# Completion tracking for the double-buffered output stores of the fused conditional transformer block

A Trainium2 kernel in raw Bass, reviewed for correctness before it was run.

## The reference

~~~python
import numpy as np
import jax
import jax.numpy as jnp
def _softmax(x, axis=-1):
    return jax.nn.softmax(x, axis=axis)
def _gelu(x):
    return jax.nn.gelu(x, approximate=True)
def _silu(x):
    return jax.nn.silu(x)
def _sigmoid(x):
    return jax.nn.sigmoid(x)
def _layernorm(x, axis=-1, eps=1e-05):
    m = jnp.mean(x, axis=axis, keepdims=True)
    v = jnp.var(x, axis=axis, keepdims=True)
    return (x - m) / jnp.sqrt(v + eps)
def _scatter_add(tgt, idx, src, axis=0):
    return tgt.at[idx].add(src)
def _segment_sum(src, seg, n):
    return jax.ops.segment_sum(src, seg, n)
kernel_name = 'mk_cond_seq_d1_seqx_r8_b9d908'
def setup_inputs(seed: int=0):
    np.random.seed(seed)
    _w = jnp.asarray
    def _rec_inputs():
        import jax
        import jax.numpy as jnp
        _rk = jax.random.key(seed)
        x = 7.22e-05 + 1 * jax.random.normal(jax.random.fold_in(_rk, 1), (8, 128, 256), jnp.float32)
        _lenS = 128 - jax.random.randint(jax.random.fold_in(_rk, 7), (8,), 0, max(1, 128 // 4) + 1, jnp.int32)
        _lenS2 = 128 - jax.random.randint(jax.random.fold_in(_rk, 8), (8,), 0, max(1, 128 // 4) + 1, jnp.int32)
        cond_2048 = 0.0061147 + 1.02565 * jax.random.normal(jax.random.fold_in(_rk, 11), (8, 256), jnp.float32)
        _validS = jnp.arange(128)[None, :] < _lenS[:, None]
        _validS2 = jnp.arange(128)[None, :] < _lenS2[:, None]
        _causal = jnp.tril(jnp.ones((128, 128), dtype=bool))
        mask_1x1xSxS_ff0 = jnp.where(jnp.ones((1, 1, 128, 128), dtype=bool), 0.0, -1000000000.0).astype(jnp.float32)
        return (x, cond_2048, mask_1x1xSxS_ff0)
    x, cond_2048, mask_1x1xSxS_ff0 = _rec_inputs()
    def _L0_cond_setup():
        import jax, jax.numpy as jnp
        import numpy as np
        B, L, C, H = (2, 256, 256, 16)
        COND = 256
        HID = 4 * C
        LN_EPS = 1e-06
        def _ln(x):
            m = jnp.mean(x, axis=-1, keepdims=True)
            v = jnp.mean((x - m) ** 2, axis=-1, keepdims=True)
            return (x - m) / jnp.sqrt(v + LN_EPS)
        def _gelu_tanh(u):
            c = np.sqrt(2.0 / np.pi).astype(np.float32)
            return 0.5 * u * (1.0 + jnp.tanh(c * (u + 0.044715 * u ** 3)))
        key = jax.random.key(seed)
        ks = jax.random.split(key, 8)
        s = 0.02
        return {'x': jax.random.normal(ks[0], (B, L, C), jnp.float32), 'cond_BD': jax.random.normal(ks[1], (B, COND), jnp.float32), 'attn_bias': jnp.zeros((1, 1, L, L), jnp.float32), 'Wqkv': jax.random.normal(ks[2], (3 * C, C), jnp.float32) * s, 'q_bias': jnp.zeros((C,), jnp.float32), 'v_bias': jnp.zeros((C,), jnp.float32), 'scale_mul_log': jnp.full((1, H, 1, 1), np.log(4.0), jnp.float32), 'Wproj': jax.random.normal(ks[3], (C, C), jnp.float32) * s, 'bproj': jnp.zeros((C,), jnp.float32), 'Wada': jax.random.normal(ks[4], (6 * C, COND), jnp.float32) * s, 'bada': jnp.zeros((6 * C,), jnp.float32), 'Wfc1': jax.random.normal(ks[5], (HID, C), jnp.float32) * s, 'bfc1': jnp.zeros((HID,), jnp.float32), 'Wfc2': jax.random.normal(ks[6], (C, HID), jnp.float32) * s, 'bfc2': jnp.zeros((C,), jnp.float32)}
    _L0_cond_all = _L0_cond_setup()
    _L0_cond_in = {k: v for k, v in _L0_cond_all.items() if k in ('Wqkv', 'q_bias', 'v_bias', 'scale_mul_log', 'Wproj', 'bproj', 'Wada', 'bada', 'Wfc1', 'bfc1', 'Wfc2', 'bfc2')}
    del _L0_cond_all
    return {'x': x, 'cond_2048': cond_2048, 'mask_1x1xSxS_ff0': mask_1x1xSxS_ff0, 'L0_cond_Wqkv': _L0_cond_in['Wqkv'], 'L0_cond_q_bias': _L0_cond_in['q_bias'], 'L0_cond_v_bias': _L0_cond_in['v_bias'], 'L0_cond_scale_mul_log': _L0_cond_in['scale_mul_log'], 'L0_cond_Wproj': _L0_cond_in['Wproj'], 'L0_cond_bproj': _L0_cond_in['bproj'], 'L0_cond_Wada': _L0_cond_in['Wada'], 'L0_cond_bada': _L0_cond_in['bada'], 'L0_cond_Wfc1': _L0_cond_in['Wfc1'], 'L0_cond_bfc1': _L0_cond_in['bfc1'], 'L0_cond_Wfc2': _L0_cond_in['Wfc2'], 'L0_cond_bfc2': _L0_cond_in['bfc2']}
def reference(x, cond_2048, mask_1x1xSxS_ff0, L0_cond_Wqkv, L0_cond_q_bias, L0_cond_v_bias, L0_cond_scale_mul_log, L0_cond_Wproj, L0_cond_bproj, L0_cond_Wada, L0_cond_bada, L0_cond_Wfc1, L0_cond_bfc1, L0_cond_Wfc2, L0_cond_bfc2):
    import jax
    import jax.numpy as jnp
    def _L0_cond_ref(x, cond_BD, attn_bias, Wqkv, q_bias, v_bias, scale_mul_log, Wproj, bproj, Wada, bada, Wfc1, bfc1, Wfc2, bfc2):
        import jax, jax.numpy as jnp
        import numpy as np
        B, L, C, H = (2, 256, 256, 16)
        COND = 256
        HID = 4 * C
        LN_EPS = 1e-06
        def _ln(x):
            m = jnp.mean(x, axis=-1, keepdims=True)
            v = jnp.mean((x - m) ** 2, axis=-1, keepdims=True)
            return (x - m) / jnp.sqrt(v + LN_EPS)
        def _gelu_tanh(u):
            c = np.sqrt(2.0 / np.pi).astype(np.float32)
            return 0.5 * u * (1.0 + jnp.tanh(c * (u + 0.044715 * u ** 3)))
        Bs, Lx, Cx = x.shape
        D = Cx // H
        ada = (jax.nn.silu(cond_BD) @ Wada.T + bada).reshape(Bs, 1, 6, Cx)
        gamma1, gamma2, scale1, scale2, shift1, shift2 = [ada[:, :, i, :] for i in range(6)]
        def attn(xin):
            qkv_bias = jnp.concatenate([q_bias, jnp.zeros_like(q_bias), v_bias])
            qkv = (xin @ Wqkv.T + qkv_bias).reshape(Bs, Lx, 3, H, D)
            qkv = jnp.transpose(qkv, (2, 0, 3, 1, 4))
            q, k, v = (qkv[0], qkv[1], qkv[2])
            sm = jnp.exp(jnp.minimum(scale_mul_log, jnp.log(jnp.float32(100.0))))
            qn = q / jnp.maximum(jnp.linalg.norm(q, axis=-1, keepdims=True), 1e-12) * sm
            kn = k / jnp.maximum(jnp.linalg.norm(k, axis=-1, keepdims=True), 1e-12)
            scores = jnp.einsum('bhqd,bhkd->bhqk', qn, kn) + attn_bias
            p = jax.nn.softmax(scores, axis=-1)
            o = jnp.einsum('bhqk,bhkd->bhqd', p, v)
            o = jnp.transpose(o, (0, 2, 1, 3)).reshape(Bs, Lx, Cx)
            return o @ Wproj.T + bproj
        x = x + attn(_ln(x) * (scale1 + 1.0) + shift1) * gamma1
        h = _gelu_tanh((_ln(x) * (scale2 + 1.0) + shift2) @ Wfc1.T + bfc1)
        x = x + (h @ Wfc2.T + bfc2) * gamma2
        return x
    x = _L0_cond_ref(x, cond_2048, mask_1x1xSxS_ff0, L0_cond_Wqkv, L0_cond_q_bias, L0_cond_v_bias, L0_cond_scale_mul_log, L0_cond_Wproj, L0_cond_bproj, L0_cond_Wada, L0_cond_bada, L0_cond_Wfc1, L0_cond_bfc1, L0_cond_Wfc2, L0_cond_bfc2)
    return x
_drawn_inputs = setup_inputs
def setup_inputs(seed=0):
    import zlib
    import numpy as np
    out = dict(_drawn_inputs(seed))
    spreads = {'L0_cond_q_bias': (0.0, 0.8),
     'L0_cond_v_bias': (0.0, 0.8),
     'L0_cond_scale_mul_log': (1.3862943649291992, 0.6),
     'L0_cond_bproj': (0.0, 0.371),
     'L0_cond_bada': (0.0, 0.415),
     'L0_cond_bfc1': (0.0, 0.8),
     'L0_cond_bfc2': (0.0, 0.374)}
    factors = {'L0_cond_Wqkv': 8.0, 'L0_cond_Wproj': 6.122}
    for name, (base, spread) in spreads.items():
        noise = np.random.default_rng([zlib.crc32(name.encode()), seed]).standard_normal(out[name].shape)
        drawn = base * np.exp(spread * noise) if base else spread * noise
        out[name] = jnp.asarray(drawn.astype(out[name].dtype))
    for name, factor in factors.items():
        out[name] = (out[name] * factor).astype(out[name].dtype)
    return out
~~~

## The kernel before

This version failed with a semaphore race:

~~~text
SemaphoreRace: DVE (I-1603) waits for semaphore $112 out_done >= 16, which can be met by SP (I-65) (incremented it to 16) and also by SP (I-67) (incremented it to 32): on hardware the wait may pass after either.
~~~

~~~python
from contextlib import ExitStack
import numpy as np
import concourse.bass as bass
from concourse import mybir
F32 = mybir.dt.float32
F16 = mybir.dt.float16
BF16 = mybir.dt.bfloat16
I32 = mybir.dt.int32
ALU = mybir.AluOpType
ACT = mybir.ActivationFunctionType
AX = mybir.AxisListType
P = 128
B, S, C, H = 8, 128, 256, 16
D = C // H
HID = 4 * C
KC = C // P
KH = HID // P
NPAIR = B // 2
TP = 2 * S
UH = 4
UB = H // UH
UP = 2 * UB
NU = B * UB
NPART = 4
VW = 3 * D + 1
LN_EPS = 1e-6
NORM_EPS = 1e-12
LOG_MAX = float(np.log(np.float32(100.0)))
F32_MAX = 3.4e38
RSQRT_MAGIC = 1597463007.0
NEWTON = 3
SMALL = {}
_at = 0
for _name, _n in (("cond", KC * B), ("bada", 12), ("bproj", KC), ("bfc1", KH), ("bfc2", KC), ("log_scale", H),
                  ("mask", S), ("ident", P), ("qk_bias", C), ("v_bias", C)):
    SMALL[_name] = (_at, _at + _n)
    _at += _n
SMALL_N = _at
S1, SH1, G1, S2, SH2, G2 = (KC * i for i in range(6))
ADA_ORDER = (2, 4, 0, 3, 5, 1)
def heads_of(n):
    u = n % UB
    return [8 * (u // 2) + 2 * i + u % 2 for i in range(UH)]
def plan():
    def project(p):
        a, b = 2 * p, 2 * p + 1
        return [[("norm1", p), ("h1", a)], [("qkv", a)], [("h1", b)], [("qkv", b), ("qk_norm", p)], [],
                [("stack", a)], [("flip", a), ("stack", b)], [("flip", b)]]
    def mlp(p):
        return [[("proj", p)], [("back", p)], [("norm2", p), ("h2", p)],
                [("fc1", (p, 0))], [("fc1", (p, 1)), ("fc1", (p, 2)), ("fc2", (p, 0))],
                [("fc1", (p, 3)), ("fc2", (p, 1)), ("fc1", (p, 4)), ("fc2", (p, 2))],
                [("fc1", (p, 5)), ("fc2", (p, 3)), ("fc1", (p, 6)), ("fc2", (p, 4))],
                [("fc1", (p, 7)), ("fc2", (p, 5)), ("fc2", (p, 6)), ("fc2", (p, 7)), ("out", p)]]
    steps = [("stats1", 0), ("ada", 0), ("stats1", 1), ("ada", 1)]
    for part in project(0):
        steps += part
    steps += [("stats1", 2), ("stats1", 3), ("scores", 0)]
    for n in range(NU):
        p, j = divmod(n, UP)
        if n + 1 < NU:
            steps.append(("scores", n + 1))
        if p > 0 and j > 0:
            steps += mlp(p - 1)[j]
        steps.append(("probs", n))
        if n > 0:
            steps.append(("values", n - 1))
            if n % UB == 0:
                steps.append(("gather", n // UB - 1))
        if p > 0 and j == 0:
            steps += mlp(p - 1)[j]
        if p + 1 < NPAIR:
            steps += project(p + 1)[j]
    steps += [("values", NU - 1), ("gather", B - 1)]
    for part in mlp(NPAIR - 1):
        steps += part
    return steps
SCHEDULE = plan()
def block_kernel(nc: bass.Bass, x_tok, x_T, small, w_ada, w_qkv, w_proj, w_fc1, w_fc2, out):
    with ExitStack() as ctx:
        def sb(name, shape, dt=F32):
            return ctx.enter_context(nc.sbuf_tensor(name, shape, dt))
        def bank(name):
            return ctx.enter_context(nc.psum_tensor(name, [P, 512], F32))
        def sem(name):
            return ctx.enter_context(nc.semaphore(name))
        ps_misc = bank("ps_misc")
        ps_qk = bank("ps_qk")
        ps_s = [bank("ps_s0"), bank("ps_s1")]
        ps_pT = bank("ps_pT")
        ps_o = bank("ps_o")
        ps_f1 = bank("ps_f1")
        ps_f2 = bank("ps_f2")
        sm = sb("sm", [P, SMALL_N])
        wada = sb("wada", [P, 12, KC, P])
        wqkv = sb("wqkv", [P, KC, 3 * C])
        wproj = sb("wproj", [P, KC, C])
        wfc1 = sb("wfc1", [P, KC, HID])
        wfc2 = sb("wfc2", [P, KH, C])
        def par(name):
            a, b = SMALL[name]
            return sm[:, a:b]
        cond = par("cond").rearrange("p (k b) -> p k b", k=KC)
        bada, bproj, bfc1, bfc2 = par("bada"), par("bproj"), par("bfc1"), par("bfc2")
        mask, ident = par("mask"), par("ident")
        ident16 = sb("ident16", [P, P], F16)
        bias_qk = sb("bias_qk", [P, 2 * C])
        silu_e = sb("silu_e", [P, KC, B])
        silu_r = sb("silu_r", [P, KC, B])
        silu = sb("silu", [P, KC, B])
        ada = sb("ada", [P, 12, B])
        g1b = sb("g1b", [P, KC, B])
        g2b = sb("g2b", [P, KC, B])
        scale_h = sb("scale_h", [P, H])
        log_c = sb("log_c", [P, H])
        xn = sb("xn", [P, B, C])
        xT = sb("xT", [P, KC, B * S])
        st6 = sb("st6", [P, 2, B, 6])
        mv = sb("mv", [P, 2, B, 2])
        rstd = sb("rstd", [P, 2, B])
        ln_a = sb("ln_a", [P, 2, B])
        ln_t = sb("ln_t", [P, 2, B])
        h1T = sb("h1T", [P, 2, KC, S])
        qk = sb("qk", [P, 4, 2, H, D])
        qk_sq = sb("qk_sq", [P, 2, 2 * H, D])
        ss = sb("ss", [P, B, 2 * H])
        qk_y = sb("qk_y", [P, B, 2 * H])
        qk_t = sb("qk_t", [P, B, 2 * H])
        v_sb = sb("v_sb", [P, 2, H, D])
        v_mid = sb("v_mid", [P, 2, H, D])
        v3 = sb("v3", [P, 4, H, VW], BF16)
        stack = sb("stack", [P, 2, 2, H, NPART, D], F16)
        qT = sb("qT", [P, 4, 8, S], F16)
        kT = sb("kT", [P, 4, 8, S], F16)
        nmax = sb("nmax", [P, 2, UH])
        e = sb("e", [P, 2, UH, S])
        pT_hi = sb("pT_hi", [P, 2, UH, S], F16)
        pT_lo = sb("pT_lo", [P, 2, UH, S], F16)
        o_sum = sb("o_sum", [P, 2, 8, D])
        o_rec = sb("o_rec", [P, 2, 8])
        o = sb("o", [P, 2, H, D])
        oT = sb("oT", [P, 2, KC, TP])
        x1T = sb("x1T", [P, KC, B * S])
        x1n = sb("x1n", [P, 2, 2, C])
        h2T = sb("h2T", [P, 2, KC, TP])
        hidT = sb("hidT", [P, 2, KH, TP])
        outT = sb("outT", [P, 2, KC, TP])
        small_in = sem("small_in")
        ada_in = [sem("ada_in0"), sem("ada_in1")]
        x_in = [sem(f"x_in{p}") for p in range(NPAIR)]
        xT_in = sem("xT_in")
        wqkv_in, wproj_in, wfc1_in, wfc2_in = sem("wqkv_in"), sem("wproj_in"), sem("wfc1_in"), sem("wfc2_in")
        out_done = sem("out_done")
        consts = sem("consts")
        ones_set = sem("ones_set")
        silu_exp = sem("silu_exp")
        silu_done = sem("silu_done")
        scale_done = sem("scale_done")
        ada_ps = sem("ada_ps")
        ada_done = sem("ada_done")
        stats1 = sem("stats1")
        rstd1 = sem("rstd1")
        xn_done = sem("xn_done")
        xnT_ps = sem("xnT_ps")
        h1_done = sem("h1_done")
        qk_ps = sem("qk_ps")
        v_ps = sem("v_ps")
        qk_sb = sem("qk_sb")
        v_done = sem("v_done")
        sq_done = sem("sq_done")
        ss_done = sem("ss_done")
        qk_rs = sem("qk_rs")
        v_hi = sem("v_hi")
        v_split = sem("v_split")
        qkn = sem("qkn")
        stack_hi = sem("stack_hi")
        stack_lo = sem("stack_lo")
        qT_ps = sem("qT_ps")
        kT_ps = sem("kT_ps")
        qT_done = sem("qT_done")
        kT_done = sem("kT_done")
        s_ps = sem("s_ps")
        s_max = sem("s_max")
        e_done = sem("e_done")
        pT_ps = sem("pT_ps")
        p_hi = sem("p_hi")
        p_lo = sem("p_lo")
        o_ps = sem("o_ps")
        o_done = sem("o_done")
        oT_ps = sem("oT_ps")
        oT_done = sem("oT_done")
        xg1 = sem("xg1")
        xg2 = sem("xg2")
        proj_ps = sem("proj_ps")
        x1_done = sem("x1_done")
        x1t_ps = sem("x1t_ps")
        x1t_done = sem("x1t_done")
        stats2 = sem("stats2")
        rstd2 = sem("rstd2")
        x1n_done = sem("x1n_done")
        x1nT_ps = sem("x1nT_ps")
        h2_done = sem("h2_done")
        fc1_ps = sem("fc1_ps")
        hid_done = sem("hid_done")
        fc2_ps = sem("fc2_ps")
        y_done = sem("y_done")
        dve_step = sem("dve_step")
        pool_step = sem("pool_step")
        def cols(b):
            return slice(b * S, (b + 1) * S)
        block = ctx.enter_context(nc.Block())
        @block.sync
        def _(sp):
            sp.dma_start(sm[:], small).then_inc(small_in, 16)
            sp.dma_start(xn[:, 0:2, :], x_tok[:, 0:2, :]).then_inc(x_in[0], 16)
            sp.dma_start(wada[:, 0:4], w_ada[:, 0:4]).then_inc(ada_in[0], 16)
            sp.dma_start(wqkv[:], w_qkv).then_inc(wqkv_in, 16)
            sp.dma_start(wada[:, 4:12], w_ada[:, 4:12]).then_inc(ada_in[1], 16)
            for p in range(1, NPAIR):
                sp.dma_start(xn[:, 2 * p:2 * p + 2, :], x_tok[:, 2 * p:2 * p + 2, :]).then_inc(x_in[p], 16)
            sp.dma_start(xT[:], x_T).then_inc(xT_in, 16)
            sp.dma_start(wproj[:], w_proj).then_inc(wproj_in, 16)
            sp.dma_start(wfc1[:], w_fc1).then_inc(wfc1_in, 16)
            sp.dma_start(wfc2[:], w_fc2).then_inc(wfc2_in, 16)
            for p in range(NPAIR):
                sp.wait_ge(y_done, p + 1)
                sp.dma_start(out[:, :, TP * p:TP * (p + 1)], outT[:, p % 2]).then_inc(out_done, 16)
                if p >= 1:
                    sp.wait_ge(out_done, 16 * (p + 1))
            sp.wait_ge(out_done, 16 * NPAIR)
        @block.gpsimd
        def _(pool):
            count = [0]
            def link(ins):
                count[0] += 1
                ins.then_inc(pool_step, 1)
                pool.wait_ge(pool_step, count[0])
            def rsqrt_steps(x, y, t):
                for it in range(NEWTON):
                    link(nc.gpsimd.tensor_tensor(t, y, y, ALU.mult))
                    link(nc.gpsimd.tensor_tensor(t, t, x, ALU.mult))
                    link(nc.gpsimd.tensor_scalar(t, t, -0.5, 1.5, ALU.mult, ALU.add))
                    last = nc.gpsimd.tensor_tensor(y, y, t, ALU.mult)
                    if it < NEWTON - 1:
                        link(last)
                return last
            nc.gpsimd.memset(v3[:, :, :, 3 * D:VW], 1.0).then_inc(ones_set, 1)
            for step, i in SCHEDULE:
                if step == "stats1":
                    pool.wait_ge(stats1, i + 1)
                    b = slice(2 * i, 2 * i + 2)
                    rsqrt_steps(ln_a[:, 0, b], rstd[:, 0, b], ln_t[:, 0, b]).then_inc(rstd1, 1)
                elif step == "qkv":
                    pool.wait_ge(v_hi, i + 1)
                    r, w = i % 2, i % 4
                    link(nc.gpsimd.tensor_tensor(v_mid[:, r], v_sb[:, r], v3[:, w, :, 0:D], ALU.subtract))
                    link(nc.gpsimd.tensor_scalar(v3[:, w, :, D:2 * D], v_mid[:, r], 1.0, None, ALU.mult))
                    nc.gpsimd.tensor_tensor(v3[:, w, :, 2 * D:3 * D], v_mid[:, r], v3[:, w, :, D:2 * D],
                                            ALU.subtract).then_inc(v_split, 1)
                elif step == "qk_norm":
                    pool.wait_ge(ss_done, 2 * i + 2)
                    if i == 0:
                        pool.wait_ge(scale_done, 1)
                    b = slice(2 * i, 2 * i + 2)
                    link(rsqrt_steps(ss[:, b], qk_y[:, b], qk_t[:, b]))
                    nc.gpsimd.tensor_tensor(qk_y[:, b, 0:H], qk_y[:, b, 0:H],
                                            scale_h[:, :].unsqueeze(1).broadcast_to([P, 2, H]),
                                            ALU.mult).then_inc(qk_rs, 1)
                elif step == "proj":
                    if i == 0:
                        pool.wait_ge(xT_in, 16)
                        pool.wait_ge(ada_done, 3)
                    for b in (2 * i, 2 * i + 1):
                        for m in range(KC):
                            last = nc.gpsimd.tensor_scalar(xT[:, m, cols(b)], xT[:, m, cols(b)], g1b[:, m, b:b + 1],
                                                           None, ALU.add)
                    last.then_inc(xg1, 1)
                elif step == "back":
                    pool.wait_ge(x1_done, i + 1)
                    for b in (2 * i, 2 * i + 1):
                        for m in range(KC):
                            last = nc.gpsimd.tensor_scalar(xT[:, m, cols(b)], x1T[:, m, cols(b)], g2b[:, m, b:b + 1],
                                                           None, ALU.add)
                    last.then_inc(xg2, 1)
                    pool.wait_ge(stats2, i + 1)
                    b = slice(2 * i, 2 * i + 2)
                    rsqrt_steps(ln_a[:, 1, b], rstd[:, 1, b], ln_t[:, 1, b]).then_inc(rstd2, 1)
        @block.scalar
        def _(act):
            act.wait_ge(small_in, 16)
            nc.scalar.activation(silu_e[:], cond, ACT.Exp, scale=-1.0).then_inc(silu_exp, 1)
            act.wait_ge(consts, 1)
            nc.scalar.activation(scale_h[:], log_c[:], ACT.Exp).then_inc(scale_done, 1)
            for step, i in SCHEDULE:
                if step == "h1":
                    act.wait_ge(xnT_ps, i + 1)
                    if i == 0:
                        act.wait_ge(ada_done, 1)
                    if i >= 2:
                        act.wait_ge(v_ps, i - 1)
                    for k in range(KC):
                        last = nc.scalar.activation(h1T[:, i % 2, k], ps_misc[:, k * S:(k + 1) * S], ACT.Identity,
                                                    bias=ada[:, SH1 + k, i:i + 1], scale=ada[:, S1 + k, i:i + 1])
                    last.then_inc(h1_done, 1)
                elif step == "qkv":
                    act.wait_ge(qk_sb, i + 1)
                    if i >= 2:
                        act.wait_ge(ss_done, i - 1)
                    nc.scalar.activation(qk_sq[:, i % 2], qk[:, i % 4].rearrange("p a h d -> p (a h) d"),
                                         ACT.Square).then_inc(sq_done, 1)
                    act.wait_ge(v_done, i + 1)
                    if i >= 4:
                        act.wait_ge(o_ps, UB * (i - 3))
                    nc.scalar.copy(v3[:, i % 4, :, 0:D], v_sb[:, i % 2]).then_inc(v_hi, 1)
                elif step == "stack":
                    act.wait_ge(qkn, i + 1)
                    if i >= 2:
                        act.wait_ge(kT_ps, i - 1)
                    nc.scalar.copy(stack[:, i % 2, 0, :, 0:2], qk[:, i % 4, 0].unsqueeze(2).broadcast_to([P, H, 2, D]))
                    nc.scalar.copy(stack[:, i % 2, 1, :, 0:4:2],
                                   qk[:, i % 4, 1].unsqueeze(2).broadcast_to([P, H, 2, D])).then_inc(stack_hi, 1)
                elif step == "flip":
                    act.wait_ge(qT_ps, i + 1)
                    if i >= 4:
                        act.wait_ge(s_ps, UB * (i - 3))
                    nc.scalar.copy(qT[:, i % 4], ps_qk[:, :].bitcast(F16).rearrange("p (j s) -> p j s", s=S)
                                   ).then_inc(qT_done, 1)
                elif step == "scores":
                    act.wait_ge(s_max, i + 1)
                    if i >= 2:
                        act.wait_ge(pT_ps, i - 1)
                    for h in range(UH):
                        last = nc.scalar.activation(e[:, i % 2, h], ps_s[i % 2][:, h * S:(h + 1) * S], ACT.Exp,
                                                    scale=-1.0, bias=nmax[:, i % 2, h:h + 1])
                    last.then_inc(e_done, 1)
                elif step == "probs":
                    act.wait_ge(pT_ps, i + 1)
                    if i >= 2:
                        act.wait_ge(o_ps, i - 1)
                    nc.scalar.copy(pT_hi[:, i % 2], ps_pT[:, :].rearrange("p (h s) -> p h s", h=UH)).then_inc(p_hi, 1)
                elif step == "gather":
                    act.wait_ge(oT_ps, i + 1)
                    p = i // 2
                    if p >= 2:
                        act.wait_ge(proj_ps, p - 1)
                    nc.scalar.copy(oT[:, p % 2, :, (i % 2) * S:(i % 2 + 1) * S],
                                   ps_misc[:, 0:C].rearrange("p (k s) -> p k s", k=KC)).then_inc(oT_done, 1)
                elif step == "back":
                    act.wait_ge(x1t_ps, i + 1)
                    if i >= 2:
                        act.wait_ge(x1nT_ps, i - 1)
                    nc.scalar.copy(x1n[:, i % 2], ps_misc[:, :].rearrange("p (b c) -> p b c", b=2)
                                   ).then_inc(x1t_done, 1)
                elif step == "h2":
                    act.wait_ge(x1nT_ps, i + 1)
                    if i == 0:
                        act.wait_ge(ada_done, 3)
                    if i >= 2:
                        act.wait_ge(fc1_ps, KH * (i - 1))
                    for k in range(KC):
                        for b in range(2):
                            last = nc.scalar.activation(
                                h2T[:, i % 2, k, b * S:(b + 1) * S], ps_misc[:, (2 * k + b) * S:(2 * k + b + 1) * S],
                                ACT.Identity, bias=ada[:, SH2 + k, 2 * i + b:2 * i + b + 1],
                                scale=ada[:, S2 + k, 2 * i + b:2 * i + b + 1])
                    last.then_inc(h2_done, 1)
                elif step == "fc1":
                    p, m = i
                    act.wait_ge(fc1_ps, KH * p + m + 1)
                    if p >= 2 and m == 0:
                        act.wait_ge(fc2_ps, p - 1)
                    src = ps_qk if p == NPAIR - 1 and m % 2 else ps_f1
                    nc.scalar.activation(hidT[:, p % 2, m], src[:, 0:TP], ACT.Gelu_apprx_tanh,
                                         bias=bfc1[:, m:m + 1]).then_inc(hid_done, 1)
        @block.vector
        def _(dve):
            count = [0]
            def link(ins):
                count[0] += 1
                ins.then_inc(dve_step, 1)
                dve.wait_ge(dve_step, count[0])
            def rsqrt_guess(y, x):
                return nc.vector.tensor_scalar(y.bitcast(I32), x.bitcast(I32), -0.5, RSQRT_MAGIC, ALU.mult, ALU.add)
            def store_gated(p, dst, src, gate, plus):
                for b in range(2):
                    for m in range(KC):
                        last = nc.vector.scalar_tensor_tensor(
                            out=dst[:, m, b * S:(b + 1) * S], in0=src[:, m * TP + b * S:m * TP + (b + 1) * S],
                            scalar=ada[:, gate + m, 2 * p + b:2 * p + b + 1], in1=plus[:, m, cols(2 * p + b)],
                            op0=ALU.mult, op1=ALU.add)
                return last
            dve.wait_ge(small_in, 16)
            nc.vector.tensor_scalar(log_c[:], par("log_scale"), LOG_MAX, None, ALU.min).then_inc(consts, 1)
            nc.vector.tensor_copy(bias_qk[:, 0:C], par("qk_bias"))
            nc.vector.memset(bias_qk[:, C:2 * C], 0.0)
            nc.vector.tensor_copy(ident16[:], ident).then_inc(consts, 1)
            dve.wait_ge(silu_exp, 1)
            link(nc.vector.tensor_scalar(silu_r[:], silu_e[:], 1.0, None, ALU.add))
            link(nc.vector.reciprocal(silu_r[:], silu_r[:]))
            nc.vector.tensor_tensor(silu[:], silu_r[:], cond, ALU.mult).then_inc(silu_done, 1)
            for step, i in SCHEDULE:
                if step == "stats1":
                    dve.wait_ge(x_in[i], 16)
                    for b in (2 * i, 2 * i + 1):
                        last = nc.vector.bn_stats(st6[:, 0, b], xn[:, b])
                    link(last)
                    for b in (2 * i, 2 * i + 1):
                        last = nc.vector.bn_aggr(mv[:, 0, b], st6[:, 0, b])
                    link(last)
                    b = slice(2 * i, 2 * i + 2)
                    link(nc.vector.tensor_scalar(ln_a[:, 0, b], mv[:, 0, b, 1], LN_EPS, None, ALU.add))
                    rsqrt_guess(rstd[:, 0, b], ln_a[:, 0, b]).then_inc(stats1, 1)
                elif step == "ada":
                    t = slice(0, 4) if i == 0 else slice(4, 12)
                    n = t.stop - t.start
                    dve.wait_ge(ada_ps, i + 1)
                    link(nc.vector.tensor_tensor(ada[:, t], (ps_f2 if i == 0 else ps_f1)[:, 0:n * B].rearrange(
                        "p (t b) -> p t b", b=B), bada[:, t].unsqueeze(2).broadcast_to([P, n, B]), ALU.add))
                    scale = S1 if i == 0 else S2
                    nc.vector.tensor_scalar(ada[:, scale:scale + KC], ada[:, scale:scale + KC], 1.0, None,
                                            ALU.add).then_inc(ada_done, 1)
                    if i == 1:
                        nc.vector.tensor_tensor(g1b[:], ada[:, G1:G1 + KC], bproj.unsqueeze(2).broadcast_to([P, KC, B]),
                                                ALU.mult)
                        nc.vector.tensor_tensor(g2b[:], ada[:, G2:G2 + KC], bfc2.unsqueeze(2).broadcast_to([P, KC, B]),
                                                ALU.mult).then_inc(ada_done, 1)
                elif step == "norm1":
                    dve.wait_ge(rstd1, i + 1)
                    for b in (2 * i, 2 * i + 1):
                        nc.vector.tensor_scalar(xn[:, b], xn[:, b], mv[:, 0, b, 0:1], rstd[:, 0, b:b + 1],
                                                ALU.subtract, ALU.mult).then_inc(xn_done, 1)
                elif step == "qkv":
                    dve.wait_ge(qk_ps, i + 1)
                    nc.vector.tensor_tensor(qk[:, i % 4].rearrange("p a h d -> p (a h d)"), ps_qk[:, :], bias_qk[:],
                                            ALU.add).then_inc(qk_sb, 1)
                    dve.wait_ge(v_ps, i + 1)
                    if i >= 2:
                        dve.wait_ge(v_split, i - 1)
                    nc.vector.tensor_tensor(v_sb[:, i % 2].rearrange("p h d -> p (h d)"), ps_misc[:, C:2 * C],
                                            par("v_bias"), ALU.add).then_inc(v_done, 1)
                    dve.wait_ge(sq_done, i + 1)
                    link(nc.vector.tensor_reduce(ss[:, i], qk_sq[:, i % 2], axis=AX.X, op=ALU.add))
                    link(nc.vector.tensor_scalar(ss[:, i], ss[:, i], NORM_EPS * NORM_EPS, None, ALU.max))
                    rsqrt_guess(qk_y[:, i], ss[:, i]).then_inc(ss_done, 1)
                elif step == "stack":
                    dve.wait_ge(qk_rs, i // 2 + 1)
                    nc.vector.tensor_tensor(
                        qk[:, i % 4].rearrange("p a h d -> p (a h) d"), qk[:, i % 4].rearrange("p a h d -> p (a h) d"),
                        qk_y[:, i].unsqueeze(2).broadcast_to([P, 2 * H, D]), ALU.mult).then_inc(qkn, 1)
                    dve.wait_ge(qkn, i + 1)
                    dve.wait_ge(stack_hi, i + 1)
                    nc.vector.tensor_tensor(stack[:, i % 2, 0, :, 2:4],
                                            qk[:, i % 4, 0].unsqueeze(2).broadcast_to([P, H, 2, D]),
                                            stack[:, i % 2, 0, :, 0:2], ALU.subtract)
                    nc.vector.tensor_tensor(stack[:, i % 2, 1, :, 1:4:2],
                                            qk[:, i % 4, 1].unsqueeze(2).broadcast_to([P, H, 2, D]),
                                            stack[:, i % 2, 1, :, 0:4:2], ALU.subtract).then_inc(stack_lo, 1)
                elif step == "flip":
                    dve.wait_ge(kT_ps, i + 1)
                    if i >= 4:
                        dve.wait_ge(s_ps, UB * (i - 3))
                    nc.vector.tensor_copy(kT[:, i % 4], ps_qk[:, :].bitcast(F16).rearrange("p (j s) -> p j s", s=S)
                                          ).then_inc(kT_done, 1)
                elif step == "scores":
                    dve.wait_ge(s_ps, i + 1)
                    for h in range(UH):
                        sc = ps_s[i % 2][:, h * S:(h + 1) * S]
                        last = nc.vector.tensor_tensor_reduce(
                            out=sc, in0=sc, in1=mask, scale=-1.0, scalar=F32_MAX, op0=ALU.add, op1=ALU.min,
                            accum_out=nmax[:, i % 2, h:h + 1])
                    last.then_inc(s_max, 1)
                elif step == "probs":
                    dve.wait_ge(p_hi, i + 1)
                    nc.vector.tensor_tensor(pT_lo[:, i % 2], ps_pT[:, :].rearrange("p (h s) -> p h s", h=UH),
                                            pT_hi[:, i % 2], ALU.subtract).then_inc(p_lo, 1)
                elif step == "values":
                    if i % 2 == 1:
                        half, b = (i % UB) // 2, i // UB
                        r = b % 2
                        dve.wait_ge(o_ps, i + 1)
                        parts = ps_o[:, 0:8 * VW].rearrange("p (h w) -> p h w", w=VW)
                        nc.vector.tensor_reduce(
                            o_sum[:, half], parts[:, :, 0:3 * D].rearrange("p h (t d) -> p h d t", t=3),
                            axis=AX.X, op=ALU.add)
                        link(nc.vector.reciprocal(o_rec[:, half], parts[:, :, 3 * D]))
                        if b >= 2:
                            dve.wait_ge(oT_ps, b - 1)
                        nc.vector.tensor_tensor(o[:, r, 8 * half:8 * half + 8], o_sum[:, half],
                                                o_rec[:, half].unsqueeze(2).broadcast_to([P, 8, D]),
                                                ALU.mult).then_inc(o_done, 1)
                elif step == "proj":
                    dve.wait_ge(proj_ps, i + 1)
                    dve.wait_ge(xg1, i + 1)
                    store_gated(i, x1T[:, :, TP * i:TP * (i + 1)], ps_f1, G1, xT).then_inc(x1_done, 1)
                elif step == "back":
                    dve.wait_ge(x1t_done, i + 1)
                    for b in range(2):
                        last = nc.vector.bn_stats(st6[:, 1, 2 * i + b], x1n[:, i % 2, b])
                    link(last)
                    for b in range(2):
                        last = nc.vector.bn_aggr(mv[:, 1, 2 * i + b], st6[:, 1, 2 * i + b])
                    link(last)
                    b = slice(2 * i, 2 * i + 2)
                    link(nc.vector.tensor_scalar(ln_a[:, 1, b], mv[:, 1, b, 1], LN_EPS, None, ALU.add))
                    rsqrt_guess(rstd[:, 1, b], ln_a[:, 1, b]).then_inc(stats2, 1)
                elif step == "norm2":
                    dve.wait_ge(rstd2, i + 1)
                    for b in range(2):
                        last = nc.vector.tensor_scalar(x1n[:, i % 2, b], x1n[:, i % 2, b], mv[:, 1, 2 * i + b, 0:1],
                                                       rstd[:, 1, 2 * i + b:2 * i + b + 1], ALU.subtract, ALU.mult)
                    last.then_inc(x1n_done, 1)
                elif step == "out":
                    dve.wait_ge(fc2_ps, i + 1)
                    dve.wait_ge(xg2, i + 1)
                    if i >= 2:
                        dve.wait_ge(out_done, 16 * (i - 1))
                    store_gated(i, outT[:, i % 2], ps_f2, G2, xT).then_inc(y_done, 1)
        @block.tensor
        def _(pe):
            free = {"misc": None, "qk": None, "f1": None, "f2": None}
            def take(name, reader, value):
                if free[name] is not None:
                    pe.wait_ge(*free[name])
                free[name] = (reader, value)
            def transpose(dst, src, idn):
                return nc.tensor.matmul(dst, src, idn, is_transpose=True)
            pe.wait_ge(consts, 2)
            for step, i in SCHEDULE:
                if step == "ada":
                    t0, t1 = (0, 4) if i == 0 else (4, 12)
                    if i == 0:
                        pe.wait_ge(silu_done, 1)
                    pe.wait_ge(ada_in[i], 16)
                    take("f2" if i == 0 else "f1", ada_done, i + 1)
                    dst = ps_f2 if i == 0 else ps_f1
                    for t in range(t0, t1):
                        for k in range(KC):
                            last = nc.tensor.matmul(dst[:, (t - t0) * B:(t - t0 + 1) * B], wada[:, t, k], silu[:, k],
                                                    start=(k == 0), stop=(k == KC - 1))
                    last.then_inc(ada_ps, 1)
                elif step == "h1":
                    pe.wait_ge(xn_done, i + 1)
                    take("misc", h1_done, i + 1)
                    for k in range(KC):
                        last = transpose(ps_misc[:, k * S:(k + 1) * S], xn[:, i, k * P:(k + 1) * P], ident)
                    last.then_inc(xnT_ps, 1)
                elif step == "qkv":
                    pe.wait_ge(h1_done, i + 1)
                    if i == 0:
                        pe.wait_ge(wqkv_in, 16)
                    take("qk", qk_sb, i + 1)
                    for k in range(KC):
                        last = nc.tensor.matmul(ps_qk[:, :], h1T[:, i % 2, k], wqkv[:, k, 0:2 * C],
                                                start=(k == 0), stop=(k == KC - 1))
                    last.then_inc(qk_ps, 1)
                    take("misc", v_done, i + 1)
                    for k in range(KC):
                        last = nc.tensor.matmul(ps_misc[:, C:2 * C], h1T[:, i % 2, k], wqkv[:, k, 2 * C:3 * C],
                                                start=(k == 0), stop=(k == KC - 1))
                    last.then_inc(v_ps, 1)
                elif step == "flip":
                    for a, (done, reader) in enumerate(((qT_ps, qT_done), (kT_ps, kT_done))):
                        pe.wait_ge(stack_lo, i + 1)
                        take("qk", reader, i + 1)
                        for j in range(H // 2):
                            last = transpose(ps_qk[:, :].bitcast(F16)[:, j * S:(j + 1) * S],
                                             stack[:, i % 2, a, 2 * j:2 * j + 2].rearrange("p h t d -> p (h t d)"),
                                             ident16[:])
                        last.then_inc(done, 1)
                elif step == "scores":
                    b = i // UB
                    pe.wait_ge(qT_done, b + 1)
                    pe.wait_ge(kT_done, b + 1)
                    if i >= 2:
                        pe.wait_ge(e_done, i - 1)
                    for n, h in enumerate(heads_of(i)):
                        rows = slice(64 * (h % 2), 64 * (h % 2) + 64)
                        last = nc.tensor.matmul(ps_s[i % 2][:, n * S:(n + 1) * S], qT[rows, b % 4, h // 2],
                                                kT[rows, b % 4, h // 2], start=True, stop=True)
                    last.then_inc(s_ps, 1)
                elif step == "probs":
                    pe.wait_ge(e_done, i + 1)
                    if i >= 1:
                        pe.wait_ge(p_lo, i)
                    for n in range(UH):
                        last = transpose(ps_pT[:, n * S:(n + 1) * S], e[:, i % 2, n], ident)
                    last.then_inc(pT_ps, 1)
                elif step == "values":
                    b = i // UB
                    pe.wait_ge(p_lo, i + 1)
                    if i == 0:
                        pe.wait_ge(ones_set, 1)
                    pe.wait_ge(v_split, b + 1)
                    if i % 2 == 0 and i >= 2:
                        pe.wait_ge(o_done, i // 2)
                    for n, h in enumerate(heads_of(i)):
                        dst = ps_o[:, (h % 8) * VW:(h % 8 + 1) * VW]
                        nc.tensor.matmul(dst, pT_hi[:, i % 2, n], v3[:, b % 4, h], start=True, stop=False)
                        last = nc.tensor.matmul(dst, pT_lo[:, i % 2, n], v3[:, b % 4, h], start=False, stop=True)
                    last.then_inc(o_ps, 1)
                elif step == "gather":
                    pe.wait_ge(o_done, 2 * i + 2)
                    take("misc", oT_done, i + 1)
                    for k in range(KC):
                        last = transpose(ps_misc[:, k * S:(k + 1) * S],
                                         o[:, i % 2, 8 * k:8 * k + 8].rearrange("p h d -> p (h d)"), ident)
                    last.then_inc(oT_ps, 1)
                elif step == "proj":
                    pe.wait_ge(oT_done, 2 * i + 2)
                    if i == 0:
                        pe.wait_ge(wproj_in, 16)
                    take("f1", x1_done, i + 1)
                    for m in range(KC):
                        for k in range(KC):
                            last = nc.tensor.matmul(ps_f1[:, m * TP:(m + 1) * TP], wproj[:, k, m * P:(m + 1) * P],
                                                    oT[:, i % 2, k], start=(k == 0), stop=(k == KC - 1))
                    last.then_inc(proj_ps, 1)
                elif step == "back":
                    pe.wait_ge(x1_done, i + 1)
                    take("misc", x1t_done, i + 1)
                    for b in range(2):
                        for k in range(KC):
                            last = transpose(ps_misc[:, (2 * b + k) * P:(2 * b + k + 1) * P],
                                             x1T[:, k, cols(2 * i + b)], ident)
                    last.then_inc(x1t_ps, 1)
                elif step == "h2":
                    pe.wait_ge(x1n_done, i + 1)
                    take("misc", h2_done, i + 1)
                    for k in range(KC):
                        for b in range(2):
                            last = transpose(ps_misc[:, (2 * k + b) * S:(2 * k + b + 1) * S],
                                             x1n[:, i % 2, b, k * P:(k + 1) * P], ident)
                    last.then_inc(x1nT_ps, 1)
                elif step == "fc1":
                    p, m = i
                    pe.wait_ge(h2_done, p + 1)
                    if p == 0 and m == 0:
                        pe.wait_ge(wfc1_in, 16)
                    other = p == NPAIR - 1 and m % 2
                    take("qk" if other else "f1", hid_done, KH * p + m + 1)
                    dst = ps_qk if other else ps_f1
                    for k in range(KC):
                        last = nc.tensor.matmul(dst[:, 0:TP], wfc1[:, k, m * P:(m + 1) * P], h2T[:, p % 2, k],
                                                start=(k == 0), stop=(k == KC - 1))
                    last.then_inc(fc1_ps, 1)
                elif step == "fc2":
                    p, m = i
                    pe.wait_ge(hid_done, KH * p + m + 1)
                    if m == 0:
                        if p == 0:
                            pe.wait_ge(wfc2_in, 16)
                        take("f2", y_done, p + 1)
                    for c in range(KC):
                        last = nc.tensor.matmul(ps_f2[:, c * TP:(c + 1) * TP], wfc2[:, m, c * P:(c + 1) * P],
                                                hidT[:, p % 2, m], start=(m == 0 and c == 0), stop=(m == KH - 1),
                                                skip_group_check=True)
                    if m == KH - 1:
                        last.then_inc(fc2_ps, 1)
def kernel(x, cond_2048, mask_1x1xSxS_ff0, L0_cond_Wqkv, L0_cond_q_bias, L0_cond_v_bias, L0_cond_scale_mul_log,
           L0_cond_Wproj, L0_cond_bproj, L0_cond_Wada, L0_cond_bada, L0_cond_Wfc1, L0_cond_bfc1, L0_cond_Wfc2,
           L0_cond_bfc2):
    import concourse.bacc as bacc
    from concourse.bass_utils import run_bass_kernel_spmd
    a = np.asarray
    def weight(w):
        n_out, n_in = w.shape
        return np.ascontiguousarray(a(w).T.reshape(n_in // P, P, n_out).transpose(1, 0, 2))
    def column(v):
        return a(v).reshape(-1, P).T
    def row(v):
        return np.broadcast_to(a(v).reshape(1, -1), (P, a(v).size))
    tiles = [KC * i + k for i in ADA_ORDER for k in range(KC)]
    small = np.concatenate([
        a(cond_2048).T.reshape(KC, P, B).transpose(1, 0, 2).reshape(P, KC * B),
        column(L0_cond_bada)[:, tiles], column(L0_cond_bproj), column(L0_cond_bfc1), column(L0_cond_bfc2),
        row(L0_cond_scale_mul_log), a(mask_1x1xSxS_ff0).reshape(S, S), np.eye(P, dtype=np.float32),
        row(L0_cond_q_bias), row(L0_cond_v_bias)], axis=1)
    w_ada = weight(L0_cond_Wada).reshape(P, KC, 12, P).transpose(0, 2, 1, 3)[:, tiles]
    arrays = {
        "x_tok": a(x).transpose(1, 0, 2),
        "x_T": a(x).reshape(B * S, KC, P).transpose(2, 1, 0),
        "small": small,
        "w_ada": w_ada,
        "w_qkv": weight(L0_cond_Wqkv),
        "w_proj": weight(L0_cond_Wproj),
        "w_fc1": weight(L0_cond_Wfc1),
        "w_fc2": weight(L0_cond_Wfc2),
    }
    arrays = {k: np.ascontiguousarray(v) for k, v in arrays.items()}
    nc = bacc.Bacc("TRN2", target_bir_lowering=False, num_devices=1)
    args = [nc.dram_tensor(k + "_dram", v.shape, F32, kind="ExternalInput").ap() for k, v in arrays.items()]
    out = nc.dram_tensor("out_dram", (P, KC, B * S), F32, kind="ExternalOutput").ap()
    block_kernel(nc, *args, out)
    r = run_bass_kernel_spmd(nc, [{k + "_dram": v for k, v in arrays.items()}], core_ids=[0])
    got = r.results[0]["out_dram"]
    return np.ascontiguousarray(got.transpose(2, 1, 0)).reshape(B, S, C)
~~~

## The change

The kernel computes the whole block in raw Bass, with hand-placed semaphores and a static schedule that overlaps attention for one pair of batches with the MLP of the pair before it. The finished pair is staged in one of two `outT` slots and stored by SP. This version gives each slot its own completion semaphore, so that VectorE waits for exactly the store that last read the slot it is about to overwrite. SP no longer stalls between stores and waits once at the end for both slots.

~~~diff
--- before.py
+++ after.py
@@ -149,9 +149,9 @@
         ada_in = [sem("ada_in0"), sem("ada_in1")]
         x_in = [sem(f"x_in{p}") for p in range(NPAIR)]
         xT_in = sem("xT_in")
         wqkv_in, wproj_in, wfc1_in, wfc2_in = sem("wqkv_in"), sem("wproj_in"), sem("wfc1_in"), sem("wfc2_in")
-        out_done = sem("out_done")
+        out_done = [sem("out_done0"), sem("out_done1")]
         consts = sem("consts")
         ones_set = sem("ones_set")
         silu_exp = sem("silu_exp")
         silu_done = sem("silu_done")
@@ -223,12 +223,11 @@
             sp.dma_start(wfc1[:], w_fc1).then_inc(wfc1_in, 16)
             sp.dma_start(wfc2[:], w_fc2).then_inc(wfc2_in, 16)
             for p in range(NPAIR):
                 sp.wait_ge(y_done, p + 1)
-                sp.dma_start(out[:, :, TP * p:TP * (p + 1)], outT[:, p % 2]).then_inc(out_done, 16)
-                if p >= 1:
-                    sp.wait_ge(out_done, 16 * (p + 1))
-            sp.wait_ge(out_done, 16 * NPAIR)
+                sp.dma_start(out[:, :, TP * p:TP * (p + 1)], outT[:, p % 2]).then_inc(out_done[p % 2], 16)
+            for r in range(2):
+                sp.wait_ge(out_done[r], 16 * (NPAIR // 2))
         @block.gpsimd
         def _(pool):
             count = [0]
             def link(ins):
@@ -512,9 +511,9 @@
                 elif step == "out":
                     dve.wait_ge(fc2_ps, i + 1)
                     dve.wait_ge(xg2, i + 1)
                     if i >= 2:
-                        dve.wait_ge(out_done, 16 * (i - 1))
+                        dve.wait_ge(out_done[i % 2], 16 * (i // 2))
                     store_gated(i, outT[:, i % 2], ps_f2, G2, xT).then_inc(y_done, 1)
         @block.tensor
         def _(pe):
             free = {"misc": None, "qk": None, "f1": None, "f2": None}
~~~

## The check

The check is the build for the chip, then a run in the instruction-level simulator with its race detector on. The run must end, and the outputs must be finite and agree with the reference within bounds. The ways it can end:

A. it passes
B. a data race: two accesses to the same memory (SBUF, PSUM or DRAM) that nothing orders, a PSUM bank conflict among them
C. a semaphore race: a wait that different increments can meet, or an increment or clear that is not ordered with a wait and can change what the wait sees
D. deadlock or hang: instructions wait on each other for ever, whether the build finds the cycle, the simulator stops, or the run times out
E. NaN or inf turns up in an output or on the way
F. wrong values: finite, but they differ from the reference by more than the check allows
G. a read of memory that was never written or still holds another tile's data, or an access out of bounds
H. the build refuses the kernel: no space, an operand or instruction that the hardware rules do not allow, or a check of the builder such as low-precision accumulation
I. the chip stops the program with an error

## The review, before the run

**Changed area: `outT` and `out_done`.** The stores for p = 0 and 2 raise `out_done[0]` to 16 and 32. Those for p = 1 and 3 do the same on `out_done[1]`.

VectorE at i = 2 and i = 3 waits `out_done[i % 2] >= 16 * (i // 2)`, which is 16 in both cases. The store that raises a slot to 32 is issued only after `sp.wait_ge(y_done, p + 1)`, and VectorE raises that value after its own wait. So only the first store of a slot can meet the wait, and a slot's two stores are never in flight together.

The Trainium skill's DMA page asks for one semaphore per in-flight slot; that now holds. The final waits ask for `16 * (NPAIR // 2)` = 32 on each, which is reachable and covers all four stores. The stores write disjoint columns of `out`. Dropping SP's wait removes a blocking edge and adds none, so no new cycle can form.

**The tail, which the earlier run may not have reached.**
- `ps_qk` in pair 3: odd `fc1` tiles take "qk", whose last reader is `kT_done` 8. Later odd tiles wait for `hid_done` 26, 28 and 30. ScalarE picks the same bank with `p == NPAIR - 1 and m % 2`.
- `ps_f1`: `proj` 3 waits for `hid_done` 24, `fc1` (3,0) for `x1_done` 4, and (3,2) for `hid_done` 25.
- `ps_f2`: `fc2` of pair p waits for `y_done` p. Only the first matmul in the bank has `start`, so the c = 1 columns overwrite at m = 0 and accumulate afterwards. This is one of the two idioms the skill's PSUM page allows.
- `hidT` slot 1 waits for `fc2_ps` 2, `h2T` for `fc1_ps` 16, `oT` for `proj_ps` 2, and `x1n` for `x1nT_ps` 2. Each names the last reader two pairs back.

**Attention buffers.**
- `ps_s` is reused after `e_done` i-1, and VectorE's in-place negation precedes `s_max`.
- `ps_pT` is reused after `p_lo`, which itself follows `p_hi`, so ScalarE and VectorE never share the bank at once.
- `ps_o` is reused after `o_done` i/2; eight heads of 49 columns give 392, within 512.
- `v3`, `qT` and `kT` have four slots, guarded by `o_ps` or `s_ps` at `UB * (i - 3)`. GPSIMD's `v3` writes inherit the guard through `v_hi`.
- `stack` waits for `kT_ps` i-1; `v_sb` waits for `v_split` i-1; `v_mid` is ordered through that chain.
- `ps_misc` always passes through `take`, which waits for its previous reader.

**Same-engine dependencies.** The VectorE and GPSIMD chains use `link` or an explicit wait, as with `qkn`. `xT` is rewritten by `back` only after `x1_done`, when VectorE has finished reading it.

**Semaphore counts.** Every compute semaphore is raised by one engine in program order. Input DMAs each have their own semaphore. One extra semaphore leaves the total below the 256 on the core, of which some are reserved.

**Layout and numerics.** `ADA_ORDER` matches the `S1…G2` offsets, and `small` is concatenated in the order of `SMALL`. The head order of `heads_of` agrees with the `ps_o` and `o` indices. The hi/lo pattern of q (0,0,1,1) against k (0,1,0,1) gives all four products. Folding the gated biases into `xT` is algebraically right. The mask is zero, so the place where `scale=-1.0` applies does not matter. Splits into two fp16 or three bf16 parts keep the error small, and three Newton steps suffice.

**Least trust:** the last pair's `ps_qk`/`ps_f1` alternation, along with the low-order fp16 parts in the scores. Both close on paper.

Chances: A 87%, B 4%, C 3%, D 1%, E 1%, F 2%, G 1%, H 1%, I 0%.

Forecast: A

## The result

The version passed the check.

## Why

The two versions differ only in how output stores are tracked. The earlier run stopped on "DVE (I-1603) waits for semaphore $112 out_done >= 16"; this run passes. The message and the pair of runs together tie the reported race to the shared semaphore.

**The race that is gone.** Before, SP issued the stores for p = 0 and p = 1 with no completion wait between them, both on one semaphore. Its `sp.wait_ge(out_done, 16 * (p + 1))` came only after the second store. VectorE's wait for 16 at trip 2 could thus be met through increments of the slot 1 store while the slot 0 store was still reading `outT`.

**Why each wait now has one source.** `.then_inc(out_done[p % 2], 16)` gives p = 0 and p = 2 one semaphore, and p = 1 and p = 3 the other. At trip 2 VectorE waits `out_done[0]` >= 16, and at trip 3 `out_done[1]` >= 16. The next store on each semaphore needs `sp.wait_ge(y_done, p + 1)`. VectorE raises `y_done` to that value by `store_gated`, after its own wait. So the count cannot pass 16 before the wait is met.

**Why dropping SP's wait is safe.** Neighbouring stores read different slots and write different columns of `out`. Stores of one slot are ordered through VectorE's wait and `y_done`. The last loop waits for 32 on each semaphore, which covers all four stores.

**A small slip in the count (not run).** The old expression `16 * (i - 1)` on the new semaphores would ask for 32 at trip 3. In code order, SP's store for p = 3 stands behind its wait for `y_done` 4, and VectorE's `y_done` 4 stands behind the wait for `out_done[1]` >= 32. VectorE would wait for SP's store and SP for VectorE, for ever. Leaving `16 * NPAIR` in the final waits would ask for 64 on semaphores that end at 32, also a hang.

**`ps_f2` accumulation.** Two column groups share the bank, and `start=(m == 0 and c == 0)` starts only once per pair. Starting on every m = 0 matmul (not run) would clear the written bits of the c = 0 columns, and the m = 1 matmul would overwrite the first term there: finite, wrong values.

**The last pair's alternating banks.** PE picks `ps_qk` with `other = p == NPAIR - 1 and m % 2`, and ScalarE picks its source with the same condition. `take` waits for the previous reader of whichever bank is chosen. A different condition on one side (not run) would read a bank holding another result.

**What the evidence does not settle.** The pass gives no error margin, so it does not show how much the hi/lo splits or three Newton steps leave in hand. No run isolates the removal of SP's wait from the split of the semaphore; keeping that wait beside two semaphores is not run.

## On a chip

Nothing shown ran on a chip. The Trainium skill's page "ScalarE: Activation LUTs" says that these functions are piecewise cubics and that `exp` was measured up to 165 ULP off, so the softmax, `silu` and GELU values may differ from the simulated ones; whether the simulator models those tables is not shown. The speed of the overlapped stores is also open, since the check does not time them.

## The review in hindsight

The forecast was right. The step that decided it was to trace who can raise each semaphore: the review notes that a slot's next store is issued only after `y_done`, and that "VectorE raises that value after its own wait. So only the first store of a slot can meet the wait". That closes the reported race. The deadlock described above is excluded by the review's count, "which is 16 in both cases": the slot's first store reaches it, and that store needs only a `y_done` that VectorE raised before the wait.

One statement is slightly off: "`fc2` of pair p waits for `y_done` p" fails for p = 0. There the previous user of `ps_f2` is the first `ada` step, so `take` waits for `ada_done` 1. The bank is still protected.

The buffer list also has gaps. It names no guard for `h1T` (`act.wait_ge(v_ps, i - 1)`), `e` (`pT_ps` i - 1), `pT_hi` (`o_ps` i - 1) or `qk_sq` (`ss_done` i - 1). It omits `qk` too, whose ScalarE readers VectorE has already waited for through `stack_hi`. All hold in the code, so the conclusion stands, but the review did not show it for them.

## What to carry to other kernels

When output stores are double-buffered, give each slot its own completion semaphore, because a count shared by two stores in flight does not say which one finished. After the split, recount every threshold against that slot's own stores, including the final waits. Then check that the next increment on the semaphore can only come after the wait has passed, or after a completion wait for the stores that the wait counts. If a wait was dropped in the same change, find the edge that still orders two uses of one slot.
